# A change to a kernel

A Trainium2 kernel in raw Bass. Each change is traced through the code before it is run; then its result is given, and at the end why.

## The inputs

From the reference program:

~~~python
kernel_name = 'mk_cond_resid_d2_seqx_r4_4d42ba'
~~~

The reference program's inputs, by name, type and shape:

~~~text
x: float32 [32, 256, 256]
cond_1024: float32 [32, 256]
L0_cond_base_up: float32 [256, 256]
L0_cond_base_down: float32 [256, 256]
L0_cond_ln_gamma: float32 [256]
L0_cond_ln_beta: float32 [256]
L0_cond_W1: float32 [256, 256]
L0_cond_bias1: float32 [256]
L0_cond_W2: float32 [256, 8192]
L0_cond_bias2: float32 [8192]
L1_cond_W: float32 [256, 512]
L1_cond_b: float32 [256]
L1_cond_alpha: float32 [256]
~~~

## The kernel

This version passes the check below.

~~~python
from contextlib import ExitStack
import concourse.bass as bass
from concourse import mybir
F32 = mybir.dt.float32
BF16 = mybir.dt.bfloat16
F16 = mybir.dt.float16
F32R = mybir.dt.float32r
ACT = mybir.ActivationFunctionType
ALU = mybir.AluOpType
AX = mybir.AxisListType
P = 128
EPS = 1e-5
GATE_BESIDE = {9: ((0, 1, "lh0"),), 10: ((0, 1, "lh1"),), 11: ((1, 1, "lh0"),), 12: ((1, 1, "lh1"),),
               13: ((0, 1, "hl0"),), 14: ((0, 1, "hl1"), (1, 1, "hl"), (0, 0, "hh")),
               15: ((0, 0, "lh"), (0, 0, "hl"), (1, 0, "hh"), (1, 0, "lh"), (1, 0, "hl0"))}
GATE_ALONE = {9: ((0, 1, "lh"), (1, 1, "lh")), 10: ((0, 1, "hl"),), 11: ((1, 1, "hl"), (0, 0, "hh")),
              12: ((1, 0, "hh"), (0, 0, "lh")), 13: ((1, 0, "lh"), (0, 0, "hl")), 14: ((1, 0, "hl"),)}
WARM_UP = 20
VARIANCE = 6
def build(nc, x, cond, base_up, base_down, gamma, beta, W1, bias1, W2, bias2, W, b, alpha, out):
    B, T, D = x.shape
    C = D // P
    R = W2.shape[1] // (4 * D)
    TB = 512 // B
    NBLK = T // TB
    TOK = B * TB
    BG = P // R
    G = B // BG
    HALF = TOK // 2
    TILE_B = P // TB
    TILES = TOK // P
    EARLY = 3 * TB // 4 - 1
    assert C == 2 and G == 2 and TILES == 4 and NBLK % 2 == 0 and NBLK >= 6
    with ExitStack() as ctx:
        def sb(name, shape, dt=F32):
            return ctx.enter_context(nc.sbuf_tensor(name, shape, dt))
        def bank(name):
            return ctx.enter_context(nc.psum_tensor(name, [P, 512], F32))
        def sem(name):
            return ctx.enter_context(nc.semaphore(name))
        pre_gate = [[bank(f"pre_gate{p}{m}") for m in range(C)] for p in range(2)]
        mlp = [bank(f"mlp{m}") for m in range(C)]
        spare = bank("spare")
        turn = bank("turn")
        ident = sb("ident", [P, P])
        mask = sb("mask", [P, TILE_B, TB])
        w_nat = sb("w_nat", [P, C, 2 * D])
        wT = sb("wT", [P, 2 * C, D])
        wh_rest = sb("wh_rest", [P, C, D])
        wh_part = sb("wh_part", [P, 3, C, D], BF16)
        down = sb("down", [P, C, D])
        up_nat = sb("up_nat", [P, C, D])
        upT = sb("upT", [P, C, D])
        down_hi, down_lo = (sb(f"down_{w}", [P, C, D], F32R) for w in ("hi", "lo"))
        up_hi, up_lo = (sb(f"up_{w}", [P, C, D], F32R) for w in ("hi", "lo"))
        wz_hi, wz_lo = (sb(f"wz_{w}", [P, C, D], F32R) for w in ("hi", "lo"))
        ones_bf = sb("ones_bf", [P, TOK], BF16)
        b_rows = sb("b_rows", [P, D])
        b_rest = sb("b_rest", [P, D])
        b_hi = sb("b_hi", [P, D], BF16)
        b_mid = sb("b_mid", [P, D], BF16)
        b_part = sb("b_part", [P, D], BF16)
        w1 = sb("w1", [P, C, D])
        w2 = sb("w2", [P, 2, 2, C, 4, P * R // 2])
        biasT = sb("biasT", [P, 4, C, R])
        w_all = sb("w_all", [P, 2, P * R])
        adapt = sb("adapt", [P, 4, C, B, R])
        a1T = sb("a1T", [P, G, D])
        b2T = sb("b2T", [P, G, D])
        cond_sb = sb("cond_sb", [B, D])
        cond_sq = sb("cond_sq", [B, D])
        cond_n = sb("cond_n", [B, D])
        stat = sb("stat", [B, 8])
        cols = sb("cols", [P, 4, C])
        leak_col = sb("leak_col", [P, C])
        condT = sb("condT", [P, C, B])
        cT = sb("cT", [P, C, B])
        hidT0 = sb("hidT0", [P, C, B])
        x_nat = sb("x_nat", [P, 2, TILES, D])
        xT = sb("xT", [P, 2, C, TOK])
        u_sb = sb("u_sb", [P, G, 2, P])
        v_sb = sb("v_sb", [P, G, 2, P])
        x_hi, x_lo = (sb(f"x_{w}", [P, C, TOK], F32R) for w in ("hi", "lo"))
        hid = sb("hid", [P, C, TOK])
        hid_hi, hid_lo = (sb(f"hid_{w}", [P, C, TOK], F32R) for w in ("hi", "lo"))
        z_hi, z_lo = (sb(f"z_{w}", [P, C, TB, B], F32R) for w in ("hi", "lo"))
        zp = sb("zp", [P, 2, C, TB, B, 2])
        h_all = sb("h_all", [P, 2, C, TB, B])
        yT = w2[:, 0, 0, 0, :, :].rearrange("p g n -> p (g n)").rearrange("p (a c t) -> p a c t", a=2, c=C)
        y_nat = w2[:, 0, 0, 1, :, :].rearrange("p g n -> p (g n)").rearrange("p (a q d) -> p a q d", a=2, q=TILES)
        gl = sb("gl", [P, C, B, 2])
        pre = [sb("pre0", [P, B, 2]), spare[:, 0:2 * B].rearrange("p (b j) -> p b j", j=2)]
        h_hi = sb("h_hi", [P, C, B], F16)
        h_lo = sb("h_lo", [P, C, B], F16)
        s_small, s_b, s_w, s_base, s_w1, s_bias2, s_x0 = (sem(n) for n in (
            "small_landed", "b_landed", "w_landed", "base_landed", "w1_landed", "bias2_landed", "cond_landed"))
        s_w2 = [[sem(f"w2_landed{j}{k}") for k in range(C)] for j in range(4)]
        s_zero = sem("zeroed")
        s_parts = sem("weight_parts_ready")
        s_ident, s_mask = sem("ident_ready"), sem("mask_ready")
        s_dve, s_act = sem("dve_chain"), sem("act_chain")
        s_prep_pe, s_prep_ev = sem("prep_matmul"), sem("prep_evacuated")
        s_wgen, s_wcopy = sem("adapters_made"), sem("adapters_copied")
        s_wturn, s_adapt = sem("adapters_turned"), sem("adapters_ready")
        s_rows_ps, s_rows = sem("adapter_rows_turned"), sem("adapter_rows_ready")
        s_pairs = sem("pairs_cleared")
        s_normed, s_cond = sem("conditioning_normed"), sem("conditioning_ready")
        s_hid0 = sem("adapter_hidden_ready")
        x_landed = [sem(f"x_landed{p}") for p in range(2)]
        y_stored = [sem(f"y_stored{p}") for p in range(2)]
        x_turned, x_copied = sem("x_turned"), sem("x_copied")
        y_turned, y_copied = sem("y_turned"), sem("y_copied")
        u_made, u_masked = sem("u_made"), sem("u_masked")
        v_made, v_masked = sem("v_made"), sem("v_masked")
        mid_made, hid_made = sem("mid_made"), sem("hid_made")
        mlp_made, z_made = sem("mlp_made"), sem("z_made")
        y_made = sem("y_made")
        last_copied = sem("last_copied")
        x_hi_made, x_lo_made = sem("x_hi_made"), sem("x_lo_made")
        hid_hi_made, hid_lo_made = sem("hid_hi_made"), sem("hid_lo_made")
        z_hi_made, z_lo_made = sem("z_hi_made"), sem("z_lo_made")
        gate_in, gate_out = sem("gate_in"), sem("gate_out")
        pre_made = sem("pre_made")
        hi_made, h_made, lo_made = sem("hi_made"), sem("h_made"), sem("lo_made")
        leaked = sem("leaked")
        def wait(eng, s, value):
            if not isinstance(value, int) or value > 0:
                eng.wait_ge(s, value)
        def landed(n, p):
            return 8 * TILES * (n - p) + 16 * TILES
        def each_block(eng, body, peeled=2):
            for n in (0, 1):
                body(n, n, 0, n + 2 < NBLK, True, n >= 1)
            with eng.Fori(1, (NBLK - peeled) // 2) as i:
                for p in range(2):
                    body(2 * i + p, p, i, True, True, True)
            for n in range(NBLK - peeled, NBLK):
                body(n, n % 2, n // 2, n + 2 < NBLK, n + 1 < NBLK, True)
        block = ctx.enter_context(nc.Block())
        @block.sync
        def _(sp):
            def load_x(n, p):
                for q in range(TILES):
                    sp.dma_start(x_nat[:, p, q, :],
                                 x[q * TILE_B:(q + 1) * TILE_B, bass.ds(n * TB, TB), :]
                                 ).then_inc(x_landed[p], 16)
            def store_y(n, p, half):
                for q in (2 * half, 2 * half + 1):
                    sp.dma_start(out[q * TILE_B:(q + 1) * TILE_B, bass.ds(n * TB, TB), :],
                                 y_nat[:, p, q, :]).then_inc(y_stored[p], 16)
            def load_w2(stage, piece):
                view = W2.rearrange("(k p) (t g j n) -> k t j p g n", p=P, t=2, g=4, j=2)
                for k in range(C):
                    sp.dma_start(w2[:, stage, piece, k, :, :], view[k, 1 - stage, piece]
                                 ).then_inc(s_w2[2 * stage + piece][k], 16)
            sp.dma_start(cond_sb[:, :], cond).then_inc(s_x0, 16)
            load_x(0, 0)
            for i, v in enumerate((gamma, beta, bias1, alpha)):
                sp.dma_start(cols[:, i, :], v.rearrange("(c p) -> p c", p=P),
                             allow_slow_non_contiguous=True).then_inc(s_small, 16)
            load_x(1, 1)
            load_w2(0, 0)
            load_w2(0, 1)
            load_w2(1, 0)
            load_w2(1, 1)
            def body(n, p, i, front, mid, back):
                if not isinstance(n, int) or n + 3 < NBLK:
                    sp.wait_ge(x_turned, 2 * (n + 2))
                    load_x(n + 3, 1 - p)
                if back:
                    for half in range(2):
                        wait(sp, y_copied, 4 * (n - 1) + 2 * half + 2)
                        store_y(n - 1, 1 - p, half)
            sp.wait_ge(x_turned, 2)
            load_x(2, 0)
            each_block(sp, body, peeled=4)
            sp.wait_ge(y_copied, 4 * (NBLK - 1) + 2)
            store_y(NBLK - 1, (NBLK - 1) % 2, 0)
            sp.wait_ge(last_copied, 2)
            store_y(NBLK - 1, (NBLK - 1) % 2, 1)
            for p in range(2):
                sp.wait_ge(y_stored[p], 16 * TILES * NBLK // 2)
        @block.gpsimd
        def _(pool):
            pool.memset(ident[:, :], 0.0).then_inc(s_ident, 1)
            pool.wait_ge(s_ident, 1)
            pool.affine_select(out=ident[:, :], in_=ident[:, :], compare_op=ALU.not_equal, fill=1.0,
                               base=0, pattern=[[-1, P]], channel_multiplier=1).then_inc(s_ident, 1)
            pool.dma_start(w_nat[:, :, :], W.rearrange("(c p) n -> p c n", p=P)).then_inc(s_w, 16)
            pool.dma_start(up_nat[:, :, :], base_up.rearrange("(c p) n -> p c n", p=P)).then_inc(s_base, 16)
            pool.dma_start(down[:, :, :], base_down.rearrange("(c p) n -> p c n", p=P)).then_inc(s_base, 16)
            pool.dma_start(w1[:, :, :], W1.rearrange("(c p) n -> p c n", p=P)).then_inc(s_w1, 16)
            pool.memset(mask[:, :, :], 1.0).then_inc(s_mask, 1)
            pool.wait_ge(s_mask, 1)
            for rows in (slice(0, P // 2), slice(P // 2, P)):
                pool.affine_select(out=mask[rows], in_=mask[rows], compare_op=ALU.is_ge, fill=0.0,
                                   base=0, pattern=[[-R, TILE_B], [0, TB]], channel_multiplier=1).then_inc(s_mask, 1)
            pool.wait_ge(s_mask, 3)
            for rows in (slice(0, P // 2), slice(P // 2, P)):
                pool.affine_select(out=mask[rows], in_=mask[rows], compare_op=ALU.is_ge, fill=0.0,
                                   base=R - 1, pattern=[[R, TILE_B], [0, TB]], channel_multiplier=-1).then_inc(s_mask, 1)
            pool.wait_ge(s_mask, 5)
            pool.memset(zp[:, :, :, :, :, 0].rearrange("p a c s b -> p (a c s b)"), 0.0).then_inc(s_pairs, 1)
        @block.tensor
        def _(pe):
            def turn_x(n, p, half):
                if half == 0:
                    pe.wait_ge(x_landed[p], landed(n, p))
                    wait(pe, x_copied, 4 * n)
                    wait(pe, x_hi_made, 4 * (n - 2))
                    wait(pe, y_copied, 4 * (n - 3))
                else:
                    pe.wait_ge(x_copied, 4 * n + 2)
                    wait(pe, x_hi_made, 4 * (n - 2) + 2 if not isinstance(n, int) or n >= 2 else 0)
                for c in range(C):
                    for q in range(2):
                        mm = pe.transpose(turn[:, (2 * c + q) * P:(2 * c + q + 1) * P],
                                          x_nat[:, p, 2 * half + q, c * P:(c + 1) * P], ident[:, :])
                mm.then_inc(x_turned, 1)
            def turn_y(n, p, half, bnk=turn):
                pe.wait_ge(y_made, 4 * n + 2 * half + 2)
                if half == 0:
                    pe.wait_ge(x_copied, 4 * min(n + 4, NBLK) if isinstance(n, int) else 4 * (n + 4))
                    pe.wait_ge(x_hi_made, 4 * min(n + 2, NBLK - 2) if isinstance(n, int) else 4 * (n + 2))
                elif bnk is turn:
                    pe.wait_ge(y_copied, 4 * n + 2)
                for q in range(2):
                    for c in range(C):
                        t0 = (2 * half + q) * P
                        mm = pe.transpose(bnk[:, (2 * q + c) * P:(2 * q + c + 1) * P],
                                          yT[:, p, c, t0:t0 + P], ident[:, :])
                mm.then_inc(y_turned, 1)
            def project(q, src, g, made, bnk):
                for k in range(C):
                    for j in range(2):
                        t0, b0 = (2 * g + j) * P, (2 * g + j) * TILE_B
                        mm = pe.matmul(bnk[j * P // 2:(j + 1) * P // 2, g * P:(g + 1) * P],
                                       adapt[:, q, k, b0:b0 + TILE_B, :]
                                       .rearrange("p b r -> p (b r)"),
                                       src[:, k, t0:t0 + P], start=(k == 0), stop=(k == C - 1))
                if g == G - 1:
                    mm.then_inc(made, 1)
            def project_x(n, p, g, bnk=mlp[1]):
                if g == 0:
                    pe.wait_ge(x_copied, 4 * (n + 1))
                    if bnk is not spare:
                        pe.wait_ge(z_made, 4 * (n - 1) + 2)
                project(2, xT[:, p, :, :], g, u_made, bnk)
            def project_hid(n, g, bnk=mlp[0]):
                if g == 0:
                    pe.wait_ge(hid_made, 4 * (n + 1))
                    wait(pe, hid_hi_made, 4 * (n - 1) + 2 if bnk is not spare else 0)
                project(1, hid[:, :, :], g, v_made, bnk)
            def product(out_cols, weights, src, m, k, start=False, stop=False):
                return pe.matmul(out_cols, weights[:, k, m * P:(m + 1) * P], src, start=start, stop=stop,
                                 skip_group_check=True)
            def down_base_f32(p, m, k, bank):
                product(bank[:, :], down, xT[:, p, k, :], m, k, start=(k == 0))
            def up_base_f32(m, k):
                product(mlp[m][:, :], upT, hid[:, k, :], m, k, start=(k == 0))
            def parts_product(bank, w_hi, w_lo, src_hi, src_lo, m, k, part, opens):
                half = slice(0, TOK) if len(part) == 2 else slice(int(part[2]) * HALF, (int(part[2]) + 1) * HALF)
                product(bank[:, half], w_lo if part[:2] == "lh" else w_hi,
                        (src_lo if part[:2] == "hl" else src_hi)[:, half], m, k,
                        start=(opens and k == 0 and part in ("hh", "hh0")))
            def down_base(n, m, k, parts):
                for part in parts:
                    if part == "hh":
                        pe.wait_ge(x_hi_made, 4 * (n - 1))
                        if k == 0 and m == 0:
                            pe.wait_ge(z_made, 4 * n)
                        if k == 0 and m == 1:
                            pe.wait_ge(u_masked, 2 * (n + 1))
                    if part[:2] == "hl":
                        pe.wait_ge(x_lo_made, 4 * (n - 1))
                    parts_product(mlp[m], down_hi, down_lo, x_hi[:, k, :], x_lo[:, k, :], m, k, part, True)
            def up_base(n, m, k, parts):
                for part in parts:
                    if part == "hh" and k == 0:
                        pe.wait_ge(hid_hi_made, 4 * n)
                        if m == 0:
                            pe.wait_ge(v_masked, 2 * (n + 1))
                    if part[:2] == "hl":
                        pe.wait_ge(hid_lo_made, 4 * (n - 1) + 2 * (k + 1))
                    parts_product(mlp[m], up_hi, up_lo, hid_hi[:, k, :], hid_lo[:, k, :], m, k, part, True)
            def down_adapter(n, m, groups=(0, 1), banks=mlp):
                pe.wait_ge(u_masked, 2 * (n + 1))
                for g in groups:
                    mm = pe.matmul(banks[m][:, g * HALF:(g + 1) * HALF], b2T[:, g, m * P:(m + 1) * P],
                                   u_sb[:, g, :, :].rearrange("p j t -> p (j t)"), start=False, stop=(g == G - 1), skip_group_check=True)
                if G - 1 in groups:
                    mm.then_inc(mid_made, 1)
            def up_adapter(n, m, groups=(0, 1)):
                pe.wait_ge(v_masked, 2 * (n + 1))
                for g in groups:
                    mm = pe.matmul(mlp[m][:, g * HALF:(g + 1) * HALF], a1T[:, g, m * P:(m + 1) * P],
                                   v_sb[:, g, :, :].rearrange("p j t -> p (j t)"), start=False, stop=(g == G - 1), skip_group_check=True)
                if G - 1 in groups:
                    mm.then_inc(mlp_made, 1)
            def gate_bias(n, p, m):
                wait(pe, gate_out, 2 * TB * (n - 1))
                pe.matmul(pre_gate[p][m][:, :], b_part[:, m * P:(m + 1) * P], ones_bf[:, :],
                          start=True, stop=False, skip_group_check=True)
            def gate_z_f32(m, k, half, stop=False):
                pe.wait_ge(z_made, 4 - 2 * k)
                steps = slice(half * TB // 2, (half + 1) * TB // 2)
                return product(pre_gate[0][m][:, half * HALF:(half + 1) * HALF], wT[:, C:2 * C, :],
                               zp[:, 0, k, steps, :, 1].rearrange("p s b -> p (s b)"), m, k, stop=stop)
            def gate_z(n, p, m, k, parts):
                for part in parts:
                    if part[:2] == "hl":
                        pe.wait_ge(z_lo_made, 4 * n - 2 * k)
                    else:
                        pe.wait_ge(z_hi_made, 4 * n - 2 * k)
                    parts_product(pre_gate[p][m], wz_hi, wz_lo,
                                  z_hi[:, k, :, :].rearrange("p s b -> p (s b)"),
                                  z_lo[:, k, :, :].rearrange("p s b -> p (s b)"), m, k, part, False)
            def side_work(s, n, p, front, mid, back):
                q = 1 - p
                if front and s == 0:
                    turn_x(n + 2, p, 0)
                if mid and s == 0:
                    project_hid(n + 1, 0)
                if mid and s == 1:
                    project_hid(n + 1, 1)
                    up_base(n + 1, 1, 0, ("hh", "lh"))
                if mid and s == 2:
                    up_base(n + 1, 1, 0, ("hl",))
                    up_base(n + 1, 1, 1, ("hh", "lh"))
                    gate_bias(n + 1, q, 0)
                if back and mid and s == 2:
                    pe.wait_ge(gate_out, 2 * (TB * n + s) + 2)
                    gate_z(n, p, 1, 0, ("hl1",))
                if mid and s == 3:
                    up_base(n + 1, 1, 1, ("hl",))
                if front and s == 3:
                    turn_x(n + 2, p, 1)
                if mid and s == 3:
                    up_base(n + 1, 0, 0, ("hh", "lh0"))
                if mid and s == 4:
                    up_adapter(n + 1, 1)
                    up_base(n + 1, 0, 0, ("lh1",))
                if mid and s == 5:
                    up_base(n + 1, 0, 0, ("hl",))
                    up_base(n + 1, 0, 1, ("hh", "lh", "hl0"))
                    gate_bias(n + 1, q, 1)
                if mid and s == 6:
                    up_base(n + 1, 0, 1, ("hl1",))
                    up_adapter(n + 1, 0)
                if front and s == 7:
                    project_x(n + 2, p, 0)
                if back and s == 7:
                    turn_y(n - 1, q, 0)
                if front and s == 8:
                    project_x(n + 2, p, 1)
                if mid and s == 8:
                    gate_z(n + 1, q, 0, 1, ("hh",))
                    gate_z(n + 1, q, 1, 1, ("hh",))
                if front and s == 9:
                    down_base(n + 2, 0, 0, ("hh", "lh", "hl"))
                    down_base(n + 2, 0, 1, ("hh",))
                if front and s == 10:
                    down_base(n + 2, 0, 1, ("lh", "hl"))
                if back and s == 10:
                    turn_y(n - 1, q, 1)
                if front and s == 11:
                    down_base(n + 2, 1, 0, ("hh", "lh", "hl"))
                    down_base(n + 2, 1, 1, ("hh",))
                if front and s == 12:
                    down_adapter(n + 2, 0)
                if front and s == 13:
                    down_base(n + 2, 1, 1, ("lh", "hl"))
                    down_adapter(n + 2, 1, (0,))
                if front and s == 14:
                    down_adapter(n + 2, 1, (1,))
                if mid:
                    for m, k, part in (GATE_BESIDE if front else GATE_ALONE).get(s, ()):
                        gate_z(n + 1, q, m, k, (part,))
                if not back and s in (0, 1, 2, 3):
                    pe.wait_ge(gate_out, 2 * s + s % 2 + 1)
                    gate_z_f32(s % 2, s // 2, 1)
            def step(n, p, s):
                if not (isinstance(n, int) and n == 0 and s == 0):
                    done = 2 * (TB * n + s) - 2
                    for k in range(C):
                        pe.wait_ge(hi_made, done + k + 1)
                        for m in range(C):
                            for w in range(3):
                                pe.matmul(pre_gate[p][m][:, s * B:(s + 1) * B],
                                          wh_part[:, w, k, m * P:(m + 1) * P], h_hi[:, k, :],
                                          start=False, stop=False, skip_group_check=True)
                    for k in range(C):
                        pe.wait_ge(lo_made, done + k + 1)
                        for m in range(C):
                            for w in range(2):
                                mm = pe.matmul(pre_gate[p][m][:, s * B:(s + 1) * B],
                                               wh_part[:, w, k, m * P:(m + 1) * P], h_lo[:, k, :],
                                               start=False, stop=(k == C - 1 and w == 1),
                                               skip_group_check=True)
                            if k == C - 1:
                                mm.then_inc(gate_in, 1)
            def turned(dst, src, n_in=P):
                pe.transpose(dst, src, ident[0:n_in, 0:n_in]).then_inc(s_prep_pe, 1)
            pe.wait_ge(s_ident, 2)
            for _ in range(WARM_UP):
                pe.transpose(mlp[0][:, 0:P], ident[:, :], ident[:, :])
            pe.wait_ge(s_w, 16)
            for i in range(2 * C):
                for j in range(C):
                    c0 = ((i % 2) * C + j) * P
                    mm = pe.transpose(pre_gate[0][i // 2][:, c0:c0 + P],
                                      w_nat[:, j, i * P:(i + 1) * P], ident[:, :])
                if i % 2:
                    mm.then_inc(s_prep_pe, 1)
            pe.wait_ge(s_base, 32)
            for i in range(C):
                for j in range(C):
                    mm = pe.transpose(spare[:, (i * C + j) * P:(i * C + j + 1) * P],
                                      up_nat[:, j, i * P:(i + 1) * P], ident[:, :])
            mm.then_inc(s_prep_pe, 1)
            turn_x(0, 0, 0)
            pe.wait_ge(s_normed, 1)
            for c in range(C):
                turned(pre_gate[1][0][:, c * B:(c + 1) * B], cond_sb[:, c * P:(c + 1) * P], B)
            for c in range(C):
                turned(pre_gate[1][0][:, (C + c) * B:(C + c + 1) * B],
                       cond_n[:, c * P:(c + 1) * P], B)
            turn_x(0, 0, 1)
            pe.wait_ge(s_w1, 16)
            pe.wait_ge(s_cond, 1)
            for m in range(C):
                for k in range(C):
                    mm = pe.matmul(pre_gate[1][1][:, m * B:(m + 1) * B], w1[:, k, m * P:(m + 1) * P],
                                   cT[:, k, :], start=(k == 0), stop=(k == C - 1))
            mm.then_inc(s_prep_pe, 1)
            def make_adapters(stage, piece, chunks=range(C)):
                for k in chunks:
                    pe.wait_ge(s_w2[2 * stage + piece][k], 16)
                    for g in range(4):
                        mm = pe.matmul(pre_gate[0][piece][g * B:(g + 1) * B, :], hidT0[:, k, :],
                                       w2[:, stage, piece, k, g, :],
                                       start=(k == 0), stop=(k == C - 1), tile_position=(0, g * B))
                if C - 1 in chunks:
                    mm.then_inc(s_wgen, 1)
            def turn_adapters(stage, banks):
                pe.wait_ge(s_wcopy, 2 * (stage + 1))
                if stage == 1:
                    pe.wait_ge(u_masked, 4)
                wv = w_all[:, stage, :].rearrange("p (d r) -> p d r", r=R)
                for rh in range(2):
                    for r in range(4):
                        mm = pe.transpose(banks[rh][:, r * P:(r + 1) * P], wv[:, :, 4 * rh + r], ident[:, :])
                    mm.then_inc(s_wturn, 1)
            def turn_rows(stage, q, bnk):
                pe.wait_ge(s_adapt, 2 * (stage + 1))
                for g in range(G):
                    for c in range(C):
                        c0 = (g * C + c) * P
                        mm = pe.transpose(bnk[:, c0:c0 + P],
                                          adapt[:, q, c, g * BG:(g + 1) * BG, :].rearrange("p b r -> p (b r)"),
                                          ident[:, :])
                mm.then_inc(s_rows_ps, 1)
            pe.wait_ge(x_copied, 4)
            for m in range(C):
                for k in range(C):
                    down_base_f32(0, m, k, mlp[m])
            pe.wait_ge(s_prep_ev, 3)
            pe.wait_ge(s_hid0, 1)
            turn_x(1, 1, 0)
            make_adapters(0, 0)
            turn_x(1, 1, 1)
            pe.wait_ge(x_copied, 8)
            for k in range(C):
                down_base_f32(1, 0, k, pre_gate[1][0])
            make_adapters(0, 1)
            down_base_f32(1, 1, 0, pre_gate[1][1])
            turn_adapters(0, (turn, spare))
            down_base_f32(1, 1, 1, pre_gate[1][1])
            make_adapters(1, 0, (0,))
            turn_rows(0, 3, pre_gate[0][1])
            for g in range(G):
                project_x(0, 0, g, spare)
            make_adapters(1, 0, (1,))
            pe.wait_ge(s_rows, 1)
            for m in range(C):
                down_adapter(0, m)
            for g in range(G):
                project_x(1, 1, g, spare)
            make_adapters(1, 1)
            pe.wait_ge(hid_made, 4)
            for k in range(C):
                up_base_f32(0, k)
            turn_adapters(1, (turn, spare))
            for k in range(C):
                up_base_f32(1, k)
            pe.wait_ge(s_adapt, 4)
            for g in range(G):
                project_hid(0, g, spare)
            turn_rows(1, 0, pre_gate[0][1])
            for m in range(C):
                down_adapter(1, m, banks=pre_gate[1])
            pe.wait_ge(s_rows, 2)
            for m in (1, 0):
                up_adapter(0, m)
            for m in range(C):
                gate_bias(0, 0, m)
            for m in range(C):
                for k in range(C):
                    pe.matmul(pre_gate[0][m][:, 0:B], wT[:, k, m * P:(m + 1) * P], condT[:, k, :],
                              start=False, stop=False, skip_group_check=True)
            for k in (1, 0):
                for m in range(C):
                    mm = gate_z_f32(m, k, 0, stop=(k == 0))
                    if k == 0:
                        mm.then_inc(gate_in, 1)
            def body(n, p, i, front, mid, back):
                for s in range(TB):
                    step(n, p, s)
                    side_work(s, n, p, front, mid, back)
            pe.wait_ge(s_parts, 3)
            each_block(nc.tensor, body)
            turn_y(NBLK - 1, (NBLK - 1) % 2, 0)
            turn_y(NBLK - 1, (NBLK - 1) % 2, 1, mlp[0])
        @block.scalar
        def _(act):
            def copy_x(n, p, half, c):
                if c == 0:
                    act.wait_ge(x_turned, 2 * n + half + 1)
                    wait(act, z_made, 4 * (n - 1))
                act.activation(xT[:, p, c, half * HALF:(half + 1) * HALF],
                               turn[:, c * HALF:(c + 1) * HALF], ACT.Copy).then_inc(x_copied, 1)
            def copy_x_hi(n, half, c):
                if half == 0 and c == 0:
                    wait(act, mid_made, 2 * n if not isinstance(n, int) or n > 2 else 0)
                act.activation(x_hi[:, c, half * HALF:(half + 1) * HALF],
                               turn[:, c * HALF:(c + 1) * HALF], ACT.Copy).then_inc(x_hi_made, 1)
            def gelu_hi_piece(n, m, half, banks=mlp):
                c0 = half * HALF
                act.activation(hid_hi[:, m, c0:c0 + HALF], banks[m][:, c0:c0 + HALF],
                               ACT.Gelu).then_inc(hid_hi_made, 1)
            def z_hi_piece(n, p, m, g):
                act.wait_ge(z_made, 4 * n + 2 * (1 - m) + g + 1)
                bs = slice(g * BG, (g + 1) * BG)
                act.activation(z_hi[:, m, :, bs], zp[:, p, m, :, bs, 1], ACT.Copy).then_inc(z_hi_made, 1)
            def copy_y(n, p, half, q):
                if q == 0:
                    act.wait_ge(y_turned, 2 * n + half + 1)
                    if half == 0:
                        wait(act, y_stored[p], 8 * TILES * (n - p))
                act.activation(y_nat[:, p, 2 * half + q, :], turn[:, q * D:(q + 1) * D],
                               ACT.Copy).then_inc(y_copied, 1)
            def gelu_piece(n, m, half, banks=mlp):
                if half == 0:
                    act.wait_ge(mid_made, 2 * n + m + 1)
                c0 = half * HALF
                act.activation(hid[:, m, c0:c0 + HALF], banks[m][:, c0:c0 + HALF],
                               ACT.Gelu).then_inc(hid_made, 1)
            def step(n, p, s):
                t2 = 2 * (TB * n + s)
                for c in range(C):
                    act.wait_ge(gate_in, t2 + c + 1)
                    act.activation(gl[:, c, :, 0], pre_gate[p][c][:, s * B:(s + 1) * B],
                                   ACT.Tanh, scale=0.5).then_inc(gate_out, 1)
                for c in range(C):
                    act.wait_ge(pre_made, t2 + c + 1)
                    act.activation(h_hi[:, c, :], pre[c][:, :, 1], ACT.Tanh).then_inc(hi_made, 1)
                    act.activation(h_all[:, p, c, s, :], pre[c][:, :, 1], ACT.Tanh).then_inc(h_made, 1)
            def side_work(s, n, p, front, mid, back):
                q = 1 - p
                for i in range(2):
                    if mid and back and s == 0:
                        gelu_hi_piece(n + 1, 1, i)
                    if front and s in (1, 4):
                        copy_x(n + 2, p, s // 4, i)
                    if front and s in (2, 5):
                        copy_x_hi(n + 2, s // 5, i)
                    if mid and s in (7, 9):
                        z_hi_piece(n + 1, q, 1 - s // 9, i)
                    if back and s in (8, 11):
                        copy_y(n - 1, q, s // 11, i)
                    if front and s in (13, 15):
                        gelu_piece(n + 2, s // 15, i)
                    if front and s == 14:
                        gelu_hi_piece(n + 2, 0, i)
            act.wait_ge(s_zero, 1)
            for i in range(3):
                nc.scalar.dma_start(b_rows[32 * i:32 * i + 1, :],
                                    b.rearrange("(a d) -> a d", a=1)).then_inc(s_b, 16)
            nc.scalar.dma_start(biasT[:, :, :, :], bias2.rearrange("(q c p r) -> p q c r", q=4, c=C, p=P)
                                ).then_inc(s_bias2, 16)
            act.wait_ge(s_dve, VARIANCE)
            act.activation(stat[:, 3:4], stat[:, 2:3], ACT.Sqrt).then_inc(s_act, 1)
            for c in range(C):
                copy_x(0, 0, 0, c)
            for c in range(C):
                copy_x(0, 0, 1, c)
            act.wait_ge(s_prep_pe, 8)
            act.wait_ge(s_small, 16 * 4)
            for m in range(C):
                last = act.activation(hidT0[:, m, :], pre_gate[1][1][:, m * B:(m + 1) * B], ACT.Gelu,
                                      bias=cols[:, 2, m:m + 1])
            last.then_inc(s_hid0, 1)
            def copy_adapters(stage):
                act.wait_ge(s_wgen, 2 * stage + 1)
                act.activation(w_all[:, stage, 0:512], pre_gate[0][0][:, :], ACT.Copy).then_inc(s_wcopy, 1)
            for c in range(C):
                copy_x(1, 1, 0, c)
            copy_adapters(0)
            for c in range(C):
                copy_x(1, 1, 1, c)
            copy_adapters(1)
            for m in range(C):
                for half in range(2):
                    gelu_piece(0, m, half)
            act.wait_ge(s_rows_ps, 2)
            act.activation(a1T[:, :, :].rearrange("p g n -> p (g n)"), pre_gate[0][1][:, :],
                           ACT.Copy).then_inc(s_rows, 1)
            act.wait_ge(v_made, 1)
            act.wait_ge(mid_made, 4)
            for m in range(C):
                for half in range(2):
                    gelu_piece(1, m, half, pre_gate[1])
                    gelu_hi_piece(1, m, half, pre_gate[1])
            def body(n, p, i, front, mid, back):
                wait(act, y_made, 4 * (n - 1))
                for s in range(TB):
                    step(n, p, s)
                    side_work(s, n, p, front, mid, back)
            each_block(nc.scalar, body)
            for q in range(2):
                copy_y(NBLK - 1, (NBLK - 1) % 2, 0, q)
        @block.vector
        def _(dve):
            def mask_piece(n, made, masked, dst, bnk, j):
                if j == 0:
                    dve.wait_ge(made, n + 1)
                rows = slice(j * P // 2, (j + 1) * P // 2)
                dve.tensor_tensor(dst[rows, :, j, :], bnk[rows, 0:G * P].rearrange("p (g t) -> p g t", g=G),
                                  mask[rows, :, :].rearrange("p (o b) s -> p o (b s)", o=1)
                                  .broadcast_to([P // 2, G, P]), ALU.mult).then_inc(masked, 1)
            def add_y(n, p, g, c, s0=0, s1=TB):
                if g == 0 and c == 0:
                    dve.wait_ge(h_made, 2 * (TB * n + s1))
                    wait(dve, y_turned, 2 * (n - 1))
                bs = slice(g * BG, (g + 1) * BG)
                return dve.scalar_tensor_tensor(
                    yT[:, p, c, g * HALF:(g + 1) * HALF].rearrange("p (b s) -> p b s", b=BG)[:, :, s0:s1],
                    zp[:, p, c, s0:s1, bs, 1].rearrange("p s b -> p b s"), 2.0,
                    h_all[:, p, c, s0:s1, bs].rearrange("p s b -> p b s"), ALU.mult, ALU.add)
            def y_piece(n, p, g, c):
                add_y(n, p, g, c).then_inc(y_made, 1)
            def z_piece(n, p, m, g):
                if g == 0:
                    dve.wait_ge(mlp_made, 2 * n + 2 - m)
                    if m == 1:
                        wait(dve, y_made, 4 * (n - 1))
                c0 = g * HALF
                dve.scalar_tensor_tensor(
                    zp[:, p, m, :, g * BG:(g + 1) * BG, 1].rearrange("p s b -> p b s"),
                    mlp[m][:, c0:c0 + HALF].rearrange("p (b s) -> p b s", b=BG), 0.5,
                    xT[:, p, m, c0:c0 + HALF].rearrange("p (b s) -> p b s", b=BG),
                    ALU.mult, ALU.add).then_inc(z_made, 1)
            def lo_part(dst, full, hi, made):
                dve.tensor_tensor(dst, full, hi.bitcast(F32), ALU.subtract).then_inc(made, 1)
            def x_lo_piece(n, p, half, c):
                dve.wait_ge(x_hi_made, 4 * (n - 2) + 2 * half + c + 1)
                tokens = slice(half * HALF, (half + 1) * HALF)
                lo_part(x_lo[:, c, tokens], xT[:, p, c, tokens], x_hi[:, c, tokens], x_lo_made)
            def hid_lo_piece(n, m, half):
                dve.wait_ge(hid_hi_made, 4 * (n - 1) + 2 * m + half + 1)
                tokens = slice(half * HALF, (half + 1) * HALF)
                lo_part(hid_lo[:, m, tokens], hid[:, m, tokens], hid_hi[:, m, tokens], hid_lo_made)
            def z_lo_piece(n, p, m, g):
                dve.wait_ge(z_hi_made, 4 * (n - 1) + 2 * (1 - m) + g + 1)
                bs = slice(g * BG, (g + 1) * BG)
                lo_part(z_lo[:, m, :, bs], zp[:, p, m, :, bs, 1], z_hi[:, m, :, bs], z_lo_made)
            def leak_h(c, state, p, s):
                dve.scalar_tensor_tensor(gl[:, c, :, 1], state, leak_col[:, c:c + 1],
                                         zp[:, p, c, s, :, 1], ALU.mult, ALU.add).then_inc(leaked, 1)
            def step(n, p, s, front, mid, back):
                t = TB * n + s
                for c in range(C):
                    dve.wait_ge(gate_out, 2 * t + c + 1)
                    dve.wait_ge(leaked, 2 * t + c + 1)
                    dve.tensor_tensor_scan(pre[c][:, :, :].rearrange("p b j -> p (b j)"),
                                           zp[:, p, c, s, :, :].rearrange("p b j -> p (b j)"),
                                           gl[:, c, :, :].rearrange("p b j -> p (b j)"),
                                           0.0, ALU.mult, ALU.add).then_inc(pre_made, 1)
                side_work(s, n, p, front, mid, back)
                for c in range(C):
                    dve.wait_ge(h_made, 2 * t + c + 1)
                    dve.tensor_tensor(h_lo[:, c, :], h_all[:, p, c, s, :], h_hi[:, c, :],
                                      ALU.subtract).then_inc(lo_made, 1)
                if not (isinstance(n, int) and t == T - 1):
                    if s == TB - 1:
                        dve.wait_ge(z_made, 4 * (n + 2))
                    for c in range(C):
                        leak_h(c, h_all[:, p, c, s, :], *((p, s + 1) if s < TB - 1 else (1 - p, 0)))
            def side_work(s, n, p, front, mid, back):
                q = 1 - p
                if back and s == 0:
                    y_piece(n - 1, q, 0, 0)
                if mid and s == 1:
                    hid_lo_piece(n + 1, 1, 0)
                if mid and s == 2:
                    mask_piece(n + 1, v_made, v_masked, v_sb, mlp[0], 0)
                if back and s in (3, 4):
                    y_piece(n - 1, q, 1, s - 3)
                if mid and s in (5, 6):
                    z_piece(n + 1, q, 1, s - 5)
                if mid and s == 7:
                    z_piece(n + 1, q, 0, 0)
                if mid and s == 8:
                    z_lo_piece(n + 1, q, 1, 0)
                if front and s == 9:
                    mask_piece(n + 2, u_made, u_masked, u_sb, mlp[1], 0)
                if mid and s in (11, 12):
                    z_lo_piece(n + 1, q, 0, s - 11)
                if front and s == 15:
                    hid_lo_piece(n + 2, 0, 0)
            def late_side_work(s, n, p, front, mid, back):
                q = 1 - p
                if not mid and s in (11, 12, 13, 14):
                    add_y(n, p, (s - 11) // 2, s % 2 ^ 1, 0, EARLY)
                if back and s == 0:
                    y_piece(n - 1, q, 0, 1)
                if mid and s == 1:
                    hid_lo_piece(n + 1, 1, 1)
                if mid and s == 2:
                    mask_piece(n + 1, v_made, v_masked, v_sb, mlp[0], 1)
                if front and s in (3, 4):
                    x_lo_piece(n + 2, p, 0, s - 3)
                if front and s in (5, 6):
                    x_lo_piece(n + 2, p, 1, s - 5)
                if mid and s == 7:
                    z_piece(n + 1, q, 0, 1)
                if mid and s == 8:
                    z_lo_piece(n + 1, q, 1, 1)
                if front and s == 9:
                    mask_piece(n + 2, u_made, u_masked, u_sb, mlp[1], 1)
                if front and s == 15:
                    hid_lo_piece(n + 2, 0, 1)
            chain = [0]
            def link(ins):
                chain[0] += 1
                ins.then_inc(s_dve, 1)
                dve.wait_ge(s_dve, chain[0])
            dve.memset(b_rows[:, :], 0.0).then_inc(s_zero, 1)
            dve.wait_ge(s_x0, 16)
            link(dve.tensor_reduce(stat[:, 0:1], cond_sb[:, :], AX.X, ALU.add))
            link(dve.tensor_scalar(stat[:, 1:2], stat[:, 0:1], 1.0 / D, None, ALU.mult))
            link(dve.tensor_scalar(cond_n[:, :], cond_sb[:, :], stat[:, 1:2], None, ALU.subtract))
            link(dve.tensor_tensor(cond_sq[:, :], cond_n[:, :], cond_n[:, :], ALU.mult))
            link(dve.tensor_reduce(stat[:, 5:6], cond_sq[:, :], AX.X, ALU.add))
            link(dve.tensor_scalar(stat[:, 2:3], stat[:, 5:6], 1.0 / D, EPS, ALU.mult, ALU.add))
            dve.wait_ge(s_act, 1)
            link(dve.reciprocal(stat[:, 4:5], stat[:, 3:4]))
            dve.tensor_scalar(cond_n[:, :], cond_n[:, :], stat[:, 4:5], None, ALU.mult).then_inc(s_normed, 1)
            dve.wait_ge(s_prep_pe, 2)
            dve.tensor_copy(wT[:, 0:C, :].rearrange("p c n -> p (c n)"), pre_gate[0][0][:, :]).then_inc(s_prep_ev, 1)
            dve.tensor_scalar(wT[:, C:2 * C, :].rearrange("p c n -> p (c n)"), pre_gate[0][1][:, :], 2.0, None,
                              ALU.mult).then_inc(s_prep_ev, 1)
            dve.wait_ge(s_prep_pe, 3)
            dve.tensor_copy(upT[:, :, :].rearrange("p c n -> p (c n)"), spare[:, :]).then_inc(s_prep_ev, 1)
            dve.wait_ge(s_small, 16 * 4)
            dve.wait_ge(s_prep_pe, 7)
            dve.tensor_copy(condT[:, :, :].rearrange("p c b -> p (c b)"), pre_gate[1][0][:, 0:C * B])
            for c in range(C):
                last = dve.tensor_scalar(cT[:, c, :], pre_gate[1][0][:, (C + c) * B:(C + c + 1) * B],
                                         cols[:, 0, c:c + 1], cols[:, 1, c:c + 1], ALU.mult, ALU.add)
            last.then_inc(s_cond, 1)
            link(dve.memset(ones_bf[:, :], 1.0))
            link(dve.memset(u_sb[:, :, :, :].rearrange("p g j t -> p (g j t)"), 0.0))
            link(dve.memset(v_sb[:, :, :, :].rearrange("p g j t -> p (g j t)"), 0.0))
            link(dve.tensor_scalar(leak_col[:, :], cols[:, 3, :], -1.0, 1.0, ALU.mult, ALU.add))
            link(dve.tensor_copy(wh_part[:, 0, :, :], wT[:, 0:C, :]))
            link(dve.tensor_tensor(wh_rest[:, :, :], wT[:, 0:C, :], wh_part[:, 0, :, :], ALU.subtract))
            link(dve.tensor_copy(wh_part[:, 1, :, :], wh_rest[:, :, :]))
            link(dve.tensor_tensor(wh_part[:, 2, :, :], wh_rest[:, :, :], wh_part[:, 1, :, :], ALU.subtract))
            dve.wait_ge(s_b, 16 * 3)
            link(dve.memset(b_part[:, :], 0.0))
            link(dve.tensor_copy(b_hi[:, :], b_rows[:, :]))
            link(dve.tensor_tensor(b_rest[:, :], b_rows[:, :], b_hi[:, :], ALU.subtract))
            link(dve.tensor_copy(b_mid[:, :], b_rest[:, :]))
            link(dve.tensor_copy(b_part[0:1, :], b_hi[0:1, :]))
            link(dve.tensor_copy(b_part[32:33, :], b_mid[32:33, :]))
            link(dve.tensor_tensor(b_part[64:65, :], b_rest[64:65, :], b_mid[64:65, :], ALU.subtract))
            dve.wait_ge(s_base, 32)
            dve.wait_ge(s_prep_ev, 3)
            for hi, lo, full in ((down_hi, down_lo, down[:, :, :]), (up_hi, up_lo, upT[:, :, :]),
                                 (wz_hi, wz_lo, wT[:, C:2 * C, :])):
                link(dve.tensor_copy(hi[:, :, :], full))
                dve.tensor_tensor(lo[:, :, :], full, hi[:, :, :].bitcast(F32), ALU.subtract).then_inc(s_parts, 1)
            def copy_adapters(stage):
                dve.wait_ge(s_wgen, 2 * stage + 2)
                dve.tensor_copy(w_all[:, stage, 512:1024], pre_gate[0][1][:, :]).then_inc(s_wcopy, 1)
            def add_bias2(stage, banks):
                q0 = 2 - 2 * stage
                for rh in range(2):
                    dve.wait_ge(s_wturn, 2 * stage + rh + 1)
                    r0 = 4 * rh
                    dve.tensor_tensor(
                        adapt[:, q0:q0 + 2, :, :, r0:r0 + 4].rearrange("p q c b r -> p (q c) b r"),
                        banks[rh][:, :].rearrange("p (r e b) -> p e b r", r=4, b=B),
                        biasT[:, q0:q0 + 2, :, r0:r0 + 4].rearrange("p q c (o r) -> p (q c) o r", o=1)
                        .broadcast_to([P, 2 * C, B, 4]), ALU.add).then_inc(s_adapt, 1)
            copy_adapters(0)
            dve.wait_ge(s_bias2, 16)
            add_bias2(0, (turn, spare))
            dve.wait_ge(s_rows_ps, 1)
            dve.tensor_copy(b2T[:, :, :].rearrange("p g n -> p (g n)"), pre_gate[0][1][:, :]).then_inc(s_rows, 1)
            dve.wait_ge(s_mask, 5)
            for n in range(2):
                for j in range(2):
                    mask_piece(n, u_made, u_masked, u_sb, spare, j)
            copy_adapters(1)
            add_bias2(1, (turn, spare))
            for j in range(2):
                mask_piece(0, v_made, v_masked, v_sb, spare, j)
            for m in (1, 0):
                for g in range(G):
                    z_piece(0, 0, m, g)
            for half in range(2):
                hid_lo_piece(1, 0, half)
            dve.wait_ge(s_pairs, 1)
            dve.wait_ge(z_made, 4)
            for c in range(C):
                leak_h(c, condT[:, c, :], 0, 0)
            def body(n, p, i, front, mid, back):
                for s in range(TB):
                    step(n, p, s, front, mid, back)
                    late_side_work(s, n, p, front, mid, back)
            each_block(nc.vector, body)
            last, p = NBLK - 1, (NBLK - 1) % 2
            for g in range(G):
                for c in range(C):
                    add_y(last, p, g, c, EARLY, TB).then_inc(y_made, 1)
            dve.wait_ge(y_stored[p], 8 * TILES * (last - p))
            dve.wait_ge(y_turned, 2 * NBLK)
            for q in range(2):
                dve.tensor_copy(y_nat[:, p, 2 + q, :], mlp[0][:, q * D:(q + 1) * D]).then_inc(last_copied, 1)
_INS = ["x", "cond_1024", "L0_cond_base_up", "L0_cond_base_down", "L0_cond_ln_gamma", "L0_cond_ln_beta",
        "L0_cond_W1", "L0_cond_bias1", "L0_cond_W2", "L0_cond_bias2", "L1_cond_W", "L1_cond_b",
        "L1_cond_alpha"]
def kernel(**inputs):
    import numpy as np
    import concourse.bacc as bacc
    from concourse.bass_utils import run_bass_kernel_spmd
    nc = bacc.Bacc("TRN2", target_bir_lowering=False, num_devices=1)
    arrays, args = {}, []
    for name in _INS:
        a = np.ascontiguousarray(inputs[name])
        arrays[f"in_{name}"] = a
        args.append(nc.dram_tensor(f"in_{name}", a.shape, mybir.dt.from_np(a.dtype), kind="ExternalInput").ap())
    shape = inputs["x"].shape
    args.append(nc.dram_tensor("out_0", shape, F32, kind="ExternalOutput").ap())
    build(nc, *args)
    r = run_bass_kernel_spmd(nc, [arrays], core_ids=[0])
    return r.results[0]["out_0"]
~~~

## The check

Each version is built for the chip and then run in the instruction-level simulator with its race detector on. The run must end, and the outputs must be finite and agree with the reference within bounds. A version can fail by a data race, a semaphore race, a deadlock, NaN or inf, wrong values, a read of memory that it has not written, or a refusal by the build. The simulator fills memory that was never written with NaN and refuses most reads of bytes that still belong to an earlier tile.

## Change 1, to the kernel above

~~~diff
--- before.py
+++ after.py
@@ -698,19 +698,21 @@
                         leak_h(c, h_all[:, p, c, s, :], *((p, s + 1) if s < TB - 1 else (1 - p, 0)))
             def side_work(s, n, p, front, mid, back):
                 q = 1 - p
-                if back and s == 0:
-                    y_piece(n - 1, q, 0, 0)
+                if mid and back and s == 0:
+                    hid_lo_piece(n + 1, 0, 1)
                 if mid and s == 1:
                     hid_lo_piece(n + 1, 1, 0)
                 if mid and s == 2:
                     mask_piece(n + 1, v_made, v_masked, v_sb, mlp[0], 0)
                 if back and s in (3, 4):
-                    y_piece(n - 1, q, 1, s - 3)
+                    y_piece(n - 1, q, s - 3, 4 - s)
                 if mid and s in (5, 6):
                     z_piece(n + 1, q, 1, s - 5)
                 if mid and s == 7:
                     z_piece(n + 1, q, 0, 0)
-                if mid and s == 8:
+                if back and s == 8:
+                    y_piece(n - 1, q, 1, 1)
+                if mid and s == 10:
                     z_lo_piece(n + 1, q, 1, 0)
                 if front and s == 9:
                     mask_piece(n + 2, u_made, u_masked, u_sb, mlp[1], 0)
@@ -723,7 +725,7 @@
                 if not mid and s in (11, 12, 13, 14):
                     add_y(n, p, (s - 11) // 2, s % 2 ^ 1, 0, EARLY)
                 if back and s == 0:
-                    y_piece(n - 1, q, 0, 1)
+                    y_piece(n - 1, q, 0, 0)
                 if mid and s == 1:
                     hid_lo_piece(n + 1, 1, 1)
                 if mid and s == 2:
@@ -734,12 +736,10 @@
                     x_lo_piece(n + 2, p, 1, s - 5)
                 if mid and s == 7:
                     z_piece(n + 1, q, 0, 1)
-                if mid and s == 8:
+                if mid and s == 10:
                     z_lo_piece(n + 1, q, 1, 1)
                 if front and s == 9:
                     mask_piece(n + 2, u_made, u_masked, u_sb, mlp[1], 1)
-                if front and s == 15:
-                    hid_lo_piece(n + 2, 0, 1)
             chain = [0]
             def link(ins):
                 chain[0] += 1
~~~

### Trace

1. Hunks in order.
 - DVE `side_work`, s==0: `y_piece(n - 1, q, 0, 0)` gives way to `hid_lo_piece(n + 1, 0, 1)` under `mid and back` (hid, hid_hi, hid_lo; waits hid_hi_made, increments hid_lo_made).
 - s in (3, 4): the arguments become `s - 3, 4 - s`, that is (g, c) = (0,1) at s=3 and (1,0) at s=4 (yT, zp, h_all; y_made).
 - s==8: `y_piece(n - 1, q, 1, 1)` is added; `z_lo_piece(n + 1, q, 1, 0)` moves to s==10 (z_lo, z_lo_made).
 - `late_side_work`, s==0: (0,1) becomes (0,0).
 - `late_side_work`: `z_lo_piece(n + 1, q, 1, 1)` moves from s==8 to s==10.
 - `late_side_work`: `hid_lo_piece(n + 2, 0, 1)` at s==15 is deleted.

2. The moved hid_lo piece: is every block still covered? The deleted call ran when `front`, for n = 0..NBLK-3, so it made blocks 2..NBLK-1. The new call runs for n = 1..NBLK-2 and makes n+1 = 2..NBLK-1. Block 1 comes from the prologue `hid_lo_piece(1, 0, half)`. The same set is covered. The order of increments stays (0,0), (0,1), (1,0), (1,1), because s=15 of the previous block precedes s=0, and s=1 follows.

3. Its wait: `hid_hi_made, 4 * (n - 1) + 2 * m + half + 1` with argument n+1 is 4n+2. ACT makes the piece with `gelu_hi_piece(n + 2, 0, i)` at s==14 of the preceding block, and those increments depend on nothing later in DVE. The reader, PE `up_base(n + 1, 1, 0, ("hl",))` at s==2, waits for hid_lo_made >= 4n+2, which the new piece completes at s=0. That closes on `pe.wait_ge(hid_lo_made, 4 * (n - 1) + 2 * (k + 1))`.

4. Could the write to hid_lo[:, 0, half 1] overtake an old reader? The last PE readers are the block-n products, run in block n-1 up to s=6 and followed by `up_adapter(n, 0)`. DVE waited for `mlp_made, 2 * n + 2 - m` (m=0) in the z_piece at s=7 of that block. TensorE matmuls complete in program order by the Trainium skill's TensorE page, so the old reads are finished. ACT overwrites hid m=0 only at s=13 of block n, behind `pre_made` waits that DVE signals well after s=0. No race here.

5. The y pieces, order and counts. In block n with back true DVE now issues: late s=0 (0,0), s=3 (0,1), s=4 (1,0), s=8 (1,1). The (0,0) call still comes first, so the h_made and y_turned waits in `add_y` still head the group. PE's `turn_y(n - 1, q, 0)` at s==7 wants 4(n-1)+2, available after s=3. `turn_y(n - 1, q, 1)` at s==10 wants 4(n-1)+4, which s=8 would supply. On the PE side the numbers fit.

6. Who else waits on y_made? ACT's body starts with `wait(act, y_made, 4 * (n - 1))`: in block n this concerns pieces issued in block n-1, all four earlier. The other one is inside DVE's `z_piece`: `if m == 1: wait(dve, y_made, 4 * (n - 1))`, reached when g == 0. The call is `z_piece(n + 1, q, 1, s - 5)` at s==5, so the argument is n+1 and the value demanded is 4n.

7. Does 4n exist by s=5? The pieces for blocks 0..n-2 give 4(n-1). In block n, before s=5, come (0,0), (0,1) and (1,0): three more. The total is 4n-1. The fourth, (1,1), stands at s==8 on the same DVE queue, behind the wait. The previous order had all four by s=4 (s=0 twice, then 3 and 4), which met 4n.

8. By hand, first trips. Block 0: back is False and no y pieces run; `z_piece(1, ...)` asks for 4*(1-1) = 0, and `wait` skips it. Block 1: n=1, p=1, mid and back True. y_made is 0 at entry; after late s=0 it is 1, after s=3 it is 2, after s=4 it is 3. At s=5 `z_piece(2, 0, 1, 0)` first waits `mlp_made` >= 2*2+2-1 = 5, which `up_adapter(2, 1)` at PE s=4 supplies, then y_made >= 4. Only `y_piece` and the epilogue's `add_y(...).then_inc(y_made, 1)` increment y_made, both on DVE later in program order. DVE never passes the wait.

9. What follows on the others: DVE issues no h_lo for step 5 of block 1, so lo_made stops and PE `step` at s=6 blocks on `pe.wait_ge(lo_made, done + k + 1)`. ACT then blocks on gate_in, and SP on y_copied. Nothing can release them. A middle trip (n=2: 8 wanted, 7 present) would stick in the same way.

10. z_lo at s=10, for completeness: z_hi pieces come at ACT s=7 and s=9; m=1 needs z_hi_made up to 4n+2, made at s=7. The order m=1 (s=10), then m=0 (s=11, 12) is preserved. PE's first hl use, s=13 `hl0` beside or m=0, k=1 `hl` at s=10 alone, waits `z_lo_made, 4 * n - 2 * k` with argument n+1, so 4n+2 for k=1. In the alone case (s=10, n = NBLK-2) PE's side_work follows step 10, and the DVE pieces at s=10 do not need PE's step 11 first. The m=1, g=0 piece is in side_work; the g=1 piece follows late in s=10 after h_made for step 10, which ACT gives without that gate_z. It would have delayed only.

11. Weighing: the DVE self-wait in block 1, step 5 is certain on every schedule, and no earlier race was found in blocks 0 and 1. New operands keep shapes, engines and memories, so no refusal by operand rules is expected. The forecast is a hang: DVE waits for a fourth y piece that sits behind the wait.

Verdict before the run: it deadlocks (chance of passing: 2 in 100).

### Result

The version deadlocked.

~~~text
DeadlockException: Deadlock detected!
simulate(): machine quiescent with 58 timeline(s) still parked — deadlock:
  core 0 I-1201: parked on SemWait { wait: SyncWait { sync_type: semaphore, id: 162, ant_name: Some("lo_made"), wait_mode: sem_ge_imm, wait_value: Some(43), wait_reg: None }, receive_overhead_ns: 29 }
  core 0 I-4012: parked on SemWai
~~~

## Trying a fix

Steps 7 to 9 of the trace found it. The printed `lo_made` wait for 43 is 2 * (16 + 6) - 2 + 1, PE's step 6 of block 1. DVE sticks at step 5: `y_made` stands at 3, 4 is demanded, and piece (1, 1) sits at `s == 8`.

~~~diff
--- before.py
+++ after.py
@@ -711,5 +711,5 @@
                 if mid and s == 7:
                     z_piece(n + 1, q, 0, 0)
-                if back and s == 8:
+                if back and s == 4:
                     y_piece(n - 1, q, 1, 1)
                 if mid and s == 10:
~~~

All four pieces now precede `z_piece` at step 5, so 4n is reached and `zp` is read before it is overwritten. The order (0,0), (0,1), (1,0), (1,1) keeps both `turn_y` counts true. The moved `hid_lo_piece` and `z_lo_piece` calls first meet full trips now; their counts and last readers hold on recount, including the block with GATE_ALONE. A missed ordering there is the remaining risk, and a small one. Chance of passing: 92 in 100.

The patched version passed the check.

The run confirms that `y_piece(n - 1, q, 1, 1)` at `s == 4` ends the deadlock and that outputs hold; it was not run on a chip. The patch cures the fault and gives up the piece's move to `s == 8`, so two y pieces stand ahead of step 4's `h_lo`. A place in `late_side_work` at `s == 4` would also precede the wait.

## Why change 1 failed

The deciding rule is code arithmetic on an in-order queue: a wait cannot be met by an increment that stands behind it on the same queue. Before the change all four y pieces were issued by s==4, so the demand of 4n was met when `z_piece` came to overwrite `zp`.

A chip would hang too: the Trainium skill's PSUM page calls the VectorE queue strict FIFO, and the increment of `y_made` that is missing comes only from a later DVE instruction.

The trace in hindsight. Steps 6 to 8 decided it, and step 9 named the `lo_made` wait at s=6 of block 1. Step 5 checked the PE waits but did not name the purpose of the DVE wait: `y_piece(n - 1, q, 1, 1)` at s==8 would read `zp` after `z_piece` had overwritten c=1 at s==5 and 6, so lowering the count alone would not do. The failing run could not settle step 10 for every block. The patched version keeps `z_lo_piece` for m=1 at s==10 and passes, which bears out that it causes no deadlock; the delay was not timed. No second fault showed.

To carry over. When a producer is moved later on an in-order queue, recount every wait on that same queue between its old and new place, with the argument actually passed. Then check which buffer reuse that wait guards before lowering its value.
